# A change to a kernel

A Trainium2 kernel in raw Bass. Each change is traced through the code before it is run; then its result is given, and at the end why.

## The inputs

From the reference program:

~~~python
kernel_name = 'mk_sandwich_d2_jaxref_r8_576b14'
~~~

The reference program's inputs, by name, type and shape:

~~~text
L0_attn_x: float32 [8, 512, 128]
L0_attn_Wq: float32 [4, 128, 128]
L0_attn_bq: float32 [4, 128]
L0_attn_Wk: float32 [4, 128, 128]
L0_attn_bk: float32 [4, 128]
L0_attn_Wv: float32 [4, 128, 128]
L0_attn_bv: float32 [4, 128]
L0_attn_Wo: float32 [4, 128, 128]
L0_attn_bo: float32 [4, 128]
L0_attn_ln1_s: float32 [4, 128]
L0_attn_ln1_b: float32 [4, 128]
L0_attn_W1: float32 [4, 128, 512]
L0_attn_b1: float32 [4, 512]
L0_attn_W2: float32 [4, 512, 128]
L0_attn_b2: float32 [4, 128]
L0_attn_ln2_s: float32 [4, 128]
L0_attn_ln2_b: float32 [4, 128]
L0_ffn_ln_gamma: float32 [128]
L0_ffn_ln_beta: float32 [128]
L0_ffn_fc1_q: int32 [128, 512]
L0_ffn_fc1_scales: float32 [1, 512]
L0_ffn_fc1_bias: float32 [512]
L0_ffn_fc2_q: int32 [512, 128]
L0_ffn_fc2_scales: float32 [4, 128]
L0_ffn_fc2_bias: float32 [128]
L1_attn_W_r: float32 [128, 128]
L1_attn_W_i: float32 [128, 128]
L1_attn_lambd: float32 [128]
L1_ffn_w_gate: float32 [352, 128]
L1_ffn_w_up: float32 [352, 128]
L1_ffn_w_down: float32 [128, 352]
~~~

## The kernel

This version passes the check below. Parts that the changes do not touch are left out, as marked.

~~~python
from contextlib import ExitStack
import concourse.bass as bass
from concourse import mybir
ALU = mybir.AluOpType
ACT = mybir.ActivationFunctionType
AX = mybir.AxisListType
F32 = mybir.dt.float32
F32R = mybir.dt.float32r
I32 = mybir.dt.int32
ds = bass.ds
P = 128
NB = 8
S = 512
C = S // P
BLOCKS = 4
FF = 512
K = FF // P
INNER = 352
JW = [128, 128, 96]
QB = 16
XB = P // QB
HB = INNER // QB
EPS_IN, EPS = 1e-6, 1e-5
QSTEPS = 9
A_BQ, A_BK, A_BV, A_COLS = 384, 385, 386, 387
B_W1, B_W2 = P, P + FF
B_BO, B_S1, B_C1, B_B1, B_B2, B_S2, B_C2, B_COLS = 1152, 1153, 1154, 1155, 1159, 1160, 1161, 1162
LN_BLOCKS = NB
PAIRS = NB // 2
LN_FFN = 0
LN_SCAN = LN_FFN + 4 * PAIRS
LN_OUT = NB + 2 * NB * BLOCKS
def sandwich(nc, x, wa, wb, wri, vecs, q1, q2, s1, s2, b2, wgu, wd, out):
    with ExitStack() as ctx:
        def sb(name, shape, dt=F32):
            return ctx.enter_context(nc.sbuf_tensor(name, shape, dt))
        def sem(name):
            return ctx.enter_context(nc.semaphore(name))
# ... lines 39 to 84 left out
        r1 = sb("r1", [P, S])
        n1 = sb("n1", [P, S])
        x1T = [sb(f"x1T{p}", [P, S]) for p in range(2)]
        hS = [sb(f"hS{p}", [P, S]) for p in range(2)]
        fS = sb("fS", [P, S])
        r2 = sb("r2", [P, S])
        n2 = sb("n2", [P, S])
        cp = [sb(f"cp{p}", [P, S]) for p in range(2)]
        nrm = [n1, r2]
        nrd = [x1T[0], x1T[1]]
        xn1 = [sb(f"xn1_{p}", [P, S]) for p in range(2)]
# ... lines 96 to 117 left out
        bank = [ctx.enter_context(nc.psum_tensor(f"bank{n}", [P, S], F32)) for n in range(8)]
        names = """waits_passed wa_in wb_in wri_in vec_in ffn_in fp4_in out_sent
            ident_ready const_ready zero_ready
            stats_read stats_ready var_ready rstd_ready norm_done r_turned x_turned xT_ready
            wri_turned wri_ready
            bias1_ready bias_ready k_done q_done v_done kneg_done qneg_done kexp_done qexp_done
# ... lines 124 to 134 left out
        def tok(ap):
            return ap.rearrange("p (c d) -> p c d", c=C)
        def row(t, b):
            return t[:, ds(b * S, S)]
        def wait(eng, name, value):
            eng.wait_ge(s[name], value)
            eng.sem_inc(s["waits_passed"], 1)
        def blocked(t, blocks):
            return t[:, 0:blocks * QB].rearrange("p (n e) -> p n e", e=QB)
        def spread(t, blocks):
            return t[:, 0:blocks].unsqueeze(2).broadcast_to([P, blocks, QB])
        block = ctx.enter_context(nc.Block())
        @block.sync
        def _(sp):
# ... lines 149 to 165 left out
            sp.dma_start(wd_sb[:], wd).then_inc(s["fp4_in"], 16)
            with sp.Fori(1, BLOCKS) as i:
                sp.wait_ge(s["vT_ready"], i * NB)
                sp.dma_start(wa_sb[:], wa[ds(i, 1)].rearrange("o p n -> (o p) n")).then_inc(s["wa_in"], 16)
                sp.wait_ge(s["xT_ready"], i * NB + NB)
                sp.dma_start(wb_sb[:], wb[ds(i, 1)].rearrange("o p n -> (o p) n")).then_inc(s["wb_in"], 16)
            with sp.Fori(0, NB) as b:
                sp.wait_ge(s["o_added"], b + 1)
                sp.dma_start(out[ds(b, 1)].rearrange("o (c p) d -> p (o c) d", p=P),
# ... lines 175 to 177 left out
        def _(pool):
# ... lines 179 to 187 left out
            def inv_std(n, slot, eps):
                wait(pool, "stats_ready", n + 1)
                pool.tensor_scalar(ve[:, slot, :], mv[:, slot, :, 1], eps, None, ALU.add).then_inc(s["var_ready"], 1)
                pool.wait_ge(s["var_ready"], n + 1)
                pool.tensor_tensor(rstd[:, slot, :], ve[:, slot, :], nhalf, ALU.pow).then_inc(s["rstd_ready"], 1)
            def inv_std2(m, g):
                wait(pool, "pstats_ready", m + 1)
                pool.tensor_scalar(pve[:, g, :], pmv[:, g, :, 1], EPS, None, ALU.add).then_inc(s["pvar_ready"], 1)
                pool.wait_ge(s["pvar_ready"], m + 1)
                pool.tensor_tensor(prs[:, g, :], pve[:, g, :], nhalf2[:], ALU.pow).then_inc(s["prstd_ready"], 1)
            def add_to_res(done, signal, src, b):
                wait(pool, done, b + 1)
                pool.tensor_tensor(row(res, b), row(res, b), src[:], ALU.add).then_inc(s[signal], 1)
            with pool.Fori(0, NB // 2) as it:
                for p in range(2):
                    inv_std(2 * it + p, p, EPS)
            pool.wait_ge(s["ffn_in"], 80)
            pool.tensor_scalar(w1f[:], q1_sb[:], -128.0, None, ALU.add).then_inc(s["w1f_step"], 1)
            pool.tensor_scalar(w2f[:], q2_sb[:], -128.0, None, ALU.add).then_inc(s["w1f_step"], 1)
            pool.wait_ge(s["w1f_step"], 2)
            pool.tensor_tensor(w1f[:], w1f[:], s1_sb[:], ALU.mult).then_inc(s["w1f_step"], 1)
            pool.tensor_tensor(w2f[:], w2f[:], s2_sb[:], ALU.mult).then_inc(s["w1f_step"], 1)
            pool.tensor_scalar(b2h[:], b2h[:], 0.5, None, ALU.mult).then_inc(s["w1f_step"], 1)
            pool.wait_ge(s["w1f_step"], 5)
            def sum1(t, b):
                wait(pool, "g2_done", t + 1)
                pool.tensor_tensor(r1[:], a1[:], row(xT, b), ALU.add).then_inc(s["sum1_done"], 1)
            def sum2(t, par):
                pool.wait_ge(s["fg_done"], t + 1)
                pool.tensor_tensor(r2[:], fS[:], x1T[par][:], ALU.add).then_inc(s["sum2_done"], 1)
            with pool.Fori(0, BLOCKS) as i:
                t0, n0 = i * NB, i * (2 * NB) + LN_BLOCKS
                w1 = wb_sb[:, B_W1:B_W1 + FF]
                wait(pool, "wb_in", i * 16 + 16)
                pool.tensor_copy(w1h[:], w1).then_inc(s["w1h_ready"], 1)
                pool.wait_ge(s["w1h_ready"], i + 1)
                pool.tensor_tensor(w1l[:], w1, w1h[:].bitcast(F32), ALU.subtract).then_inc(s["w1l_ready"], 1)
                sum1(t0, 0)
                inv_std(n0, 1, EPS_IN)
                sum1(t0 + 1, 1)
                def step(b, par, ln, prev=True, nxt=True, nxt2=True):
                    if prev:
                        sum2(t0 + b - 1, 1 - par)
                    if nxt:
                        inv_std(ln, 1, EPS_IN)
                    if prev:
                        inv_std(ln + int(nxt), 0, EPS_IN)
                    if nxt2:
                        sum1(t0 + b + 2, b + 2)
                step(0, 0, n0 + 1, prev=False)
                with pool.Fori(0, NB // 2 - 2) as j:
                    for u in range(2):
                        step(j * 2 + 1 + u, (1 + u) % 2, n0 + j * 4 + 2 + 2 * u)
                step(NB - 3, 1, n0 + 2 * NB - 6)
                step(NB - 2, 0, n0 + 2 * NB - 4, nxt2=False)
                step(NB - 1, 1, n0 + 2 * NB - 2, nxt=False, nxt2=False)
                sum2(t0 + NB - 1, 1)
                inv_std(n0 + 2 * NB - 1, 0, EPS_IN)
            def norm_of_norm(m, j):
                own = [0]
                def step(ins):
                    own[0] += 1
                    ins.then_inc(s["prs2_step"], 1)
                    wait(pool, "prs2_step", j * 5 + own[0])
                pool.wait_ge(s["prstd_ready"], m + 1)
                step(pool.tensor_tensor(prs2[:, 0, :], prs[:, 0, :], prs[:, 0, :], ALU.mult))
                step(pool.tensor_tensor(prs2[:, 0, :], prs2[:, 0, :], pmv[:, 0, :, 1], ALU.mult))
                step(pool.tensor_scalar(prs2[:, 0, :], prs2[:, 0, :], EPS, None, ALU.add))
                step(pool.tensor_tensor(prs2[:, 0, :], prs2[:, 0, :], nhalf2[:], ALU.pow))
                pool.tensor_tensor(prs2[:, 0, :], prs2[:, 0, :], prs[:, 0, :], ALU.mult).then_inc(s["prs2_step"], 1)
            def ffn_step(j, m, nxt=True, prev=True, body=True):
                if body:
                    for p in range(2):
                        pool.wait_ge(s["xn1_ready"], j * 2 + (p + 1))
                        if prev:
                            pool.wait_ge(s["rr_done"], j * 2 + (p - 1))
                        pool.tensor_tensor(tok(xnb[p][:]), tok(xn1[p][:]),
                                           b2h[:].unsqueeze(1).broadcast_to([P, C, P]), ALU.add)\
                            .then_inc(s["xnb_done"], 1)
                if nxt:
                    inv_std2(m, 0)
                if prev:
                    inv_std2(m + int(nxt), 1)
                if nxt:
                    for p in range(2):
                        add_to_res("a_normed", "a_added", nrm[p], j * 2 + (2 + p))
                if prev:
                    for p in range(2):
                        add_to_res("d_normed", "d_added", nrd[p], j * 2 + (p - 2))
                m = m + int(nxt) + int(prev)
                if nxt:
                    inv_std2(m, 0)
                    norm_of_norm(m, j + 1)
                if prev:
                    inv_std2(m + int(nxt), 1)
            ffn_step(-1, LN_FFN, prev=False, body=False)
            ffn_step(0, LN_FFN + 2, prev=False)
            with pool.Fori(1, PAIRS - 1) as j:
                ffn_step(j, j * 4 + LN_FFN)
            ffn_step(PAIRS - 1, LN_FFN + 4 * PAIRS - 4, nxt=False)
            ffn_step(PAIRS, LN_FFN + 4 * PAIRS - 2, nxt=False, body=False)
            def minus_mean(m, jx):
                pool.wait_ge(s["prstd_ready"], m + 1)
                pool.tensor_tensor(prs2[:, 1, :], prs[:, 1, :], pmv[:, 1, :, 0], ALU.mult)\
                    .then_inc(s["prs2_step"], 1)
                wait(pool, "prs2_step", jx * 2 + (5 * PAIRS + 1))
                pool.tensor_scalar(prs2[:, 1, :], prs2[:, 1, :], -1.0, None, ALU.mult).then_inc(s["prs2_step"], 1)
            def quant_tail(q, m, t, scale, dst, blocks):
                w = blocks * QB
                pool.wait_ge(s["quant_half"], q + 1)
                pool.tensor_tensor(t[:, 0:w], t[:, 0:w], m[:, 0:w], ALU.subtract)\
                    .then_inc(s["quant_sub"], 1)
                pool.wait_ge(s["quant_sub"], q + 1)
                pool.tensor_tensor(dst, blocked(t, blocks), spread(scale, blocks), ALU.mult)\
                    .then_inc(s["quant_done"], 1)
            def scan_step(j, m, prev=True, body=True):
                if body:
                    inv_std2(m, 0)
                if prev:
                    inv_std2(m + int(body), 1)
                    minus_mean(m + int(body), j - 1)
                if body:
                    for p in range(2):
                        add_to_res("s_normed", "s_added", nrm[p], j * 2 + p)
                if prev:
                    for p in range(2):
                        quant_tail(j * 2 + (p - 2), qmx[p], qtx[p], scl[p], blocked(xh[p], C * XB), C * XB)
            scan_step(0, LN_SCAN, prev=False)
            with pool.Fori(1, PAIRS) as j:
                scan_step(j, j * 2 + (LN_SCAN - 1))
            scan_step(PAIRS, LN_SCAN + 2 * PAIRS - 1, body=False)
            def out_norm(b, par):
                n = b + LN_OUT
                inv_std(n, par, EPS)
                pool.wait_ge(s["rstd_ready"], n + 1)
                pool.tensor_tensor(nmr[:, par, :], rstd[:, par, :], mv[:, par, :, 0], ALU.mult)\
                    .then_inc(s["nmr_step"], 1)
                wait(pool, "nmr_step", b * 2 + 1)
                pool.tensor_scalar(nmr[:, par, :], nmr[:, par, :], -1.0, None, ALU.mult).then_inc(s["nmr_step"], 1)
                add_to_res("o_normed", "o_added", nrm[par], b)
            def fp4_step(b, par, prev=True):
                quant_tail(b + NB, qm[par], qt[par], scl[par], hq[par].rearrange("p c (n e) -> p (c n) e", e=QB),
                           C * HB)
                if prev:
                    out_norm(b - 1, 1 - par)
            fp4_step(0, 0, prev=False)
            with pool.Fori(0, NB // 2 - 1) as j:
                for u in range(2):
                    fp4_step(j * 2 + (1 + u), 1 - u)
# ... lines 337 to 339 left out
        def _(act):
            act.wait_ge(s["wri_turned"], 1)
            act.activation(wriT[:].rearrange("p w d -> p (w d)"), bank[0][:, 0:2 * P], ACT.Identity)\
               .then_inc(s["wri_ready"], 1)
            with act.Fori(0, NB // 2) as it:
                for p in range(2):
                    wait(act, "x_turned", it * 2 + p + 1)
                    act.activation(row(xT, it * 2 + p), bank[6 + p][:], ACT.Identity).then_inc(s["xT_ready"], 1)
            act.wait_ge(s["const_ready"], 3)
            with act.Fori(0, BLOCKS) as i:
                t0, n0 = i * NB, i * (2 * NB) + LN_BLOCKS
                act.preload_act_table_set("natural_log_exp_and_others")
                act.wait_ge(s["bias_ready"], i + 1)
# ... lines 353 to 361 left out
                        act.activation(eQ[par], eQ[par], ACT.Exp, scale=-1.0).then_inc(s["qexp_done"], 1)
                    if late:
                        act.wait_ge(s["k_ready"], t0 + b)
                        act.activation(inv[1 - par], Q[1 - par], ACT.Ln, bias=eps_col[:],
                                       scale=ksum[:, 1 - par:2 - par]).then_inc(s["log_done"], 1)
                    if now:
                        act.wait_ge(s["kneg_done"], t0 + b + 1)
                        act.activation(eK[par], eK[par], ACT.Exp, scale=-1.0).then_inc(s["kexp_done"], 1)
                    if late:
                        act.wait_ge(s["log_done"], t0 + b)
                        act.activation(inv[1 - par], inv[1 - par], ACT.Exp, scale=-1.0)\
                           .then_inc(s["inv_done"], 1)
                exps(0, 0, True, False)
                with act.Fori(0, NB // 2 - 1) as j:
                    for u in range(2):
                        exps(j * 2 + 1 + u, (1 + u) % 2, True, True)
                exps(NB - 1, 1, True, True)
                exps(NB, 0, False, True)
                act.preload_act_table_set("gelu_apprx_tanh_and_others")
                act.wait_ge(s["wb_in"], i * 16 + 16)
                def gelu_a(b):
                    act.wait_ge(s["wo_done"], t0 + b + 1)
                    act.activation(a1[:], bank[0][:], ACT.Gelu_apprx_tanh, bias=wb_sb[:, B_BO:B_BO + 1])\
                       .then_inc(s["g1_done"], 1)
                def gelu_b(b):
                    act.wait_ge(s["g1_done"], t0 + b + 1)
                    act.activation(a1[:], a1[:], ACT.Gelu_apprx_tanh).then_inc(s["g2_done"], 1)
                def gelu_h(b, c):
                    act.wait_ge(s["h_done"], (t0 + b) * 4 + (c + 1))
                    act.activation(hS[c % 2][:], bank[1 + c % 2][:], ACT.Gelu_apprx_tanh,
                                   bias=wb_sb[:, B_B1 + c:B_B1 + c + 1]).then_inc(s["hg_done"], 1)
                def gelu_f(b):
                    act.wait_ge(s["f_done"], t0 + b + 1)
                    act.activation(fS[:], bank[3][:], ACT.Gelu_apprx_tanh, bias=wb_sb[:, B_B2:B_B2 + 1])\
                       .then_inc(s["fg_done"], 1)
                def scale1(n, par):
                    act.wait_ge(s["x_turned"], n + 1)
                    act.activation(x1T[par][:], bank[5][:], ACT.Identity, bias=wb_sb[:, B_C1:B_C1 + 1],
                                   scale=wb_sb[:, B_S1:B_S1 + 1]).then_inc(s["x1_ready"], 1)
                    act.activation(x1h[par][:], bank[5][:], ACT.Identity, bias=wb_sb[:, B_C1:B_C1 + 1],
                                   scale=wb_sb[:, B_S1:B_S1 + 1]).then_inc(s["x1h_ready"], 1)
                def scale2(n, b):
                    wait(act, "x_turned", n + 1)
                    act.activation(row(xT, b), bank[7][:], ACT.Identity, bias=wb_sb[:, B_C2:B_C2 + 1],
                                   scale=wb_sb[:, B_S2:B_S2 + 1]).then_inc(s["xT_ready"], 1)
                def step(b, par, ln, prev=True, nxt=True, nxt2=True):
                    if prev:
                        gelu_f(b - 1)
                    gelu_h(b, 0)
                    gelu_h(b, 1)
                    if nxt2:
                        gelu_a(b + 2)
                    gelu_h(b, 2)
                    if nxt2:
                        gelu_b(b + 2)
                    if nxt:
                        scale1(ln, 1 - par)
                    gelu_h(b, 3)
                    if prev:
                        scale2(ln + int(nxt), b - 1)
                gelu_a(0)
                gelu_b(0)
                scale1(n0, 0)
                gelu_a(1)
                gelu_b(1)
                step(0, 0, n0 + 1, prev=False)
                with act.Fori(0, NB // 2 - 2) as j:
                    for u in range(2):
                        step(j * 2 + 1 + u, (1 + u) % 2, n0 + j * 4 + 2 + 2 * u)
                step(NB - 3, 1, n0 + 2 * NB - 6)
                step(NB - 2, 0, n0 + 2 * NB - 4, nxt2=False)
                step(NB - 1, 1, n0 + 2 * NB - 2, nxt=False, nxt2=False)
                gelu_f(NB - 1)
                scale2(n0 + 2 * NB - 1, NB - 1)
            act.preload_act_table_set("silu_and_others")
            act.wait_ge(s["vec_in"], 16)
            act.wait_ge(s["xT_ready"], NB + NB * BLOCKS)
            def copy_x4(j):
                for p in range(2):
                    act.activation(cp[p][:], row(xT, j * 2 + p), ACT.Identity).then_inc(s["x4_copied"], 1)
            def scale_h(j):
                for p in range(2):
                    act.wait_ge(s["h_turned"], j * 2 + (p + 1))
                    act.activation(hT[p][:], bank[6 + p][:], ACT.Identity, bias=vec_sb[:, 1:2],
                                   scale=vec_sb[:, 0:1]).then_inc(s["hT_ready"], 1)
            def copy_xT(j):
                for p in range(2):
                    wait(act, "e_turned", j * 2 + (p + 1))
                    act.activation(row(xT, j * 2 + p), bank[6 + p][:], ACT.Identity).then_inc(s["xT_ready"], 1)
            def ffn_step(j, nxt=True, prev=True):
                if nxt:
                    copy_x4(j + 1)
                for p in range(2):
                    for k in range(K):
                        act.wait_ge(s["h_done"], j * 8 + (4 * NB * BLOCKS + 4 * p + k + 1))
                        act.activation(y[p][:, k, :], bank[k % 2][:], ACT.Silu,
                                       bias=vec_sb[:, 2 + k:3 + k]).then_inc(s["silu_done"], 1)
                if prev:
                    copy_xT(j - 1)
                if nxt:
                    scale_h(j + 1)
            copy_x4(0)
            scale_h(0)
            ffn_step(0, prev=False)
            with act.Fori(1, PAIRS - 1) as j:
                ffn_step(j)
            ffn_step(PAIRS - 1, nxt=False)
            copy_xT(PAIRS - 1)
            act.preload_act_table_set("natural_log_exp_and_others")
            act.activation(lam[:, 0:1], vec_sb[:, 6:7], ACT.Abs).then_inc(s["lam_step"], 1)
            act.wait_ge(s["lam_step"], 1)
            act.activation(lam[:, 1:2], lam[:, 0:1], ACT.Exp, scale=-1.0).then_inc(s["lam_step"], 1)
            act.wait_ge(s["lam_step"], 2)
            act.activation(lam[:, 2:3], lam[:, 1:2], ACT.Ln, bias=1.0).then_inc(s["lam_step"], 1)
            act.preload_act_table_set("exp_and_others")
            act.wait_ge(s["lamx_step"], 9)
            def gate(b):
                for g, t in enumerate((rT, iT)):
                    wait(act, "ri_done", b * 2 + (g + 1))
                    act.activation(row(t, b), bank[2 * (b % 2) + g][:], ACT.Tanh, scale=0.5)\
                       .then_inc(s["gates_done"], 1)
            def decay(b):
                act.wait_ge(s["gates_done"], 2 * b + 2)
                act.activation(row(vT, b), row(rT, b), ACT.Exp, bias=lam[:, 6:7], scale=lam[:, 6:7])\
                   .then_inc(s["decay_done"], 1)
                act.activation(row(rT, b), row(rT, b), ACT.Exp, bias=lam[:, 7:8], scale=lam[:, 7:8])\
                   .then_inc(s["decay_done"], 1)
# ... lines 489 to 505 left out
            def scan_step(j):
                wait(act, "prs2_step", j * 2 + 5 * PAIRS)
                for p in range(2):
                    for c in range(C):
                        k = p * C + c
                        last = act.activation(xn1[p][:, c * P:(c + 1) * P],
                                              res[:, ds(j * 2 * S + ((p - 2) * S + c * P), P)],
                                              ACT.Identity, bias=prs2[:, 1, k:k + 1], scale=prs[:, 1, k:k + 1])
                    last.then_inc(s["x_normed"], 1)
                for p in range(2):
                    wait(act, "x_turned2", j * 2 + (p - 1))
                    act.activation(row(xT, j * 2 + (p - 2)), bank[6 + p][:], ACT.Identity).then_inc(s["xq_ready"], 1)
            with act.Fori(1, PAIRS + 1) as j:
                scan_step(j)
            def copy_x(b, par):
                act.activation(hT[par][:], row(xT, b), ACT.Identity).then_inc(s["xh_copied"], 1)
            def gate_silu(b, cs):
                for c in cs:
                    act.wait_ge(s["g_done"], b * C + (c + 1))
                    act.activation(sg[c % 2][:], bank[c % 2][:, 0:INNER], ACT.Silu).then_inc(s["sg_done"], 1)
            def copy_h(b, par):
                for i in range(3):
                    act.wait_ge(s["t_turned"], b * 3 + (i + 1))
                    act.activation(hqT[i][0:JW[i], :], bank[4 + (par + i) % 2][0:JW[i], :], ACT.Identity)\
                       .then_inc(s["t_ready"], 1)
            def out_norm(b, par):
                wait(act, "nmr_step", b * 2 + 2)
                for c in range(C):
                    last = act.activation(nrm[par][:, c * P:(c + 1) * P], bank[6 + par][:, c * P:(c + 1) * P],
                                          ACT.Identity, bias=nmr[:, par, c:c + 1], scale=rstd[:, par, c:c + 1])
                last.then_inc(s["o_normed"], 1)
            def fp4_step(b, par, prev=True, prev2=True, nxt=True, nxt2=True):
                if nxt2:
                    copy_x(b + 2, par)
                if nxt:
                    gate_silu(b + 1, (2, 3))
                if prev:
                    copy_h(b - 1, 1 - par)
                if prev2:
                    out_norm(b - 2, par)
                if nxt2:
                    gate_silu(b + 2, (0, 1))
            act.wait_ge(s["xq_ready"], NB)
# ... lines 549 to 551 left out
            gate_silu(1, (0, 1))
            fp4_step(0, 0, prev=False, prev2=False)
            fp4_step(1, 1, prev2=False)
            with act.Fori(1, NB // 2 - 1) as j:
                for u in range(2):
                    fp4_step(j * 2 + u, u)
            fp4_step(NB - 2, 0, nxt2=False)
            fp4_step(NB - 1, 1, nxt=False, nxt2=False)
            fp4_step(NB, 0, nxt=False, nxt2=False)
            out_norm(NB - 1, 1)
        @block.tensor
        def _(pe):
            def turn(dst, src, signal):
                for c in range(C):
                    last = pe.transpose(dst[:, c * P:(c + 1) * P], src[:, c * P:(c + 1) * P], ident[:])
                last.then_inc(signal, 1)
# ... lines 568 to 570 left out
            pe.transpose(bank[0][:, P:2 * P], wri_sb[:, 1, :], ident[:]).then_inc(s["wri_turned"], 1)
            with pe.Fori(0, NB // 2) as it:
                for p in range(2):
                    pe.wait_ge(s["norm_done"], it * 2 + p + 1)
                    turn(bank[6 + p], xh[p], s["x_turned"])
            with pe.Fori(0, BLOCKS) as i:
                t0, n0 = i * NB, i * (2 * NB) + LN_BLOCKS
                pe.wait_ge(s["xT_ready"], t0 + NB)
                wait(pe, "wa_in", i * 16 + 16)
                def kqv(b, par):
                    pe.wait_ge(s["qkv_used"], t0 + b + 1)
                    xin = row(xT, b)
                    pe.matmul(bank[2 + par][:], wa_sb[:, 0:P], xin, start=True, stop=True).then_inc(s["q_done"], 1)
                    pe.matmul(bank[par][:], wa_sb[:, P:2 * P], xin, start=True, stop=True).then_inc(s["k_done"], 1)
                    pe.matmul(bank[4 + par][:], wa_sb[:, 2 * P:3 * P], xin, start=True, stop=True)\
                      .then_inc(s["v_done"], 1)
                with pe.Fori(0, NB // 2) as j:
                    for u in range(2):
                        kqv(j * 2 + u, u)
                pe.wait_ge(s["vT_ready"], t0 + NB)
                pe.wait_ge(s["wb_in"], i * 16 + 16)
                wait(pe, "w1l_ready", i + 1)
                def wo(b):
                    pe.matmul(bank[0][:], wb_sb[:, 0:P], row(vT, b), start=True, stop=True).then_inc(s["wo_done"], 1)
                def in1(t):
                    pe.wait_ge(s["sum1_done"], t + 1)
                    turn(bank[4], r1, s["r_turned"])
                def out1(n):
                    pe.wait_ge(s["norm_done"], n + 1)
                    turn(bank[5], n1, s["x_turned"])
                def in2(t):
                    pe.wait_ge(s["sum2_done"], t + 1)
                    turn(bank[6], r2, s["r_turned"])
                def out2(n):
                    pe.wait_ge(s["norm_done"], n + 1)
                    turn(bank[7], n2, s["x_turned"])
                def up(b, par, c):
                    if c == 0:
                        pe.wait_ge(s["x1l_ready"], t0 + b + 1)
                    hi, lo = (w[:, c * P:(c + 1) * P] for w in (w1h, w1l))
                    pe.matmul(bank[1 + c % 2][:], hi, x1h[par][:], start=True, stop=False)
                    pe.matmul(bank[1 + c % 2][:], hi, x1l[par][:], start=False, stop=False)
                    pe.matmul(bank[1 + c % 2][:], lo, x1h[par][:], start=False, stop=True).then_inc(s["h_done"], 1)
                def down(b, c, prev):
                    if c == 0 and prev:
                        pe.wait_ge(s["fg_done"], t0 + b)
                    pe.wait_ge(s["hg_done"], (t0 + b) * 4 + (c + 1))
                    mm = pe.matmul(bank[3][:], wb_sb[:, B_W2 + c * P:B_W2 + (c + 1) * P], hS[c % 2][:],
                                   start=(c == 0), stop=(c == K - 1))
                    if c == K - 1:
                        mm.then_inc(s["f_done"], 1)
                def step(b, par, ln, prev=True, nxt=True, nxt2=True):
                    if nxt:
                        in1(t0 + b + 1)
                    up(b, par, 0)
                    up(b, par, 1)
                    if nxt2:
                        wo(b + 2)
                    if prev:
                        in2(t0 + b - 1)
                    down(b, 0, prev)
                    up(b, par, 2)
                    down(b, 1, prev)
                    if nxt:
                        out1(ln)
                    up(b, par, 3)
                    down(b, 2, prev)
                    if prev:
                        out2(ln + int(nxt))
                    down(b, 3, prev)
                wo(0)
                in1(t0)
                wo(1)
                out1(n0)
                step(0, 0, n0 + 1, prev=False)
                with pe.Fori(0, NB // 2 - 2) as j:
                    for u in range(2):
                        step(j * 2 + 1 + u, (1 + u) % 2, n0 + j * 4 + 2 + 2 * u)
                step(NB - 3, 1, n0 + 2 * NB - 6)
                step(NB - 2, 0, n0 + 2 * NB - 4, nxt2=False)
                step(NB - 1, 1, n0 + 2 * NB - 2, nxt=False, nxt2=False)
                in2(t0 + NB - 1)
                out2(n0 + 2 * NB - 1)
            pe.wait_ge(s["xT_ready"], NB + NB * BLOCKS)
            pe.wait_ge(s["w1f_step"], 5)
            def in_a(j):
                for p in range(2):
                    pe.wait_ge(s["x4_copied"], j * 2 + (p + 1))
                    turn(bank[4 + p], cp[p], s["a_turned"])
            def out_h(j):
                for p in range(2):
                    pe.wait_ge(s["xh_ready"], j * 2 + (p + 1))
                    turn(bank[6 + p], xh[p], s["h_turned"])
            def out_e(j):
                for p in range(2):
                    pe.wait_ge(s["e_normed"], j * 2 + (p + 1))
                    turn(bank[6 + p], xe[p], s["e_turned"])
            def ffn_step(j, nxt=True, prev=True):
                if nxt:
                    in_a(j + 1)
                for p in range(2):
                    pe.wait_ge(s["hT_ready"], j * 2 + (p + 1))
                    for k in range(K):
                        if 4 * p + k >= 2:
                            pe.wait_ge(s["silu_done"], j * 8 + (4 * p + k - 1))
                        pe.matmul(bank[k % 2][:], w1f[:, k * P:(k + 1) * P], hT[p][:], start=True, stop=True)\
                          .then_inc(s["h_done"], 1)
                for p in range(2):
                    pe.wait_ge(s["silu_done"], j * 8 + (4 * p + 4))
                    if prev:
                        pe.wait_ge(s["rr_done"], j * 2 + (p - 1))
                    for c in range(C):
                        for k in range(K):
                            mm = pe.matmul(bank[2 + p][:, c * P:(c + 1) * P], y[p][:, k, c * P:(c + 1) * P],
                                           w2f[:, k, :], start=(k == 0), stop=(k == K - 1))
                    mm.then_inc(s["z_done"], 1)
                if prev:
                    out_e(j - 1)
                if nxt:
                    if prev:
                        wait(pe, "xT_ready", j * 2 + (NB + NB * BLOCKS))
                    out_h(j + 1)
            in_a(0)
            out_h(0)
            ffn_step(0, prev=False)
            with pe.Fori(1, PAIRS - 1) as j:
                ffn_step(j)
            ffn_step(PAIRS - 1, nxt=False)
            pe.wait_ge(s["xT_ready"], NB * BLOCKS + 2 * NB - 2)
            out_e(PAIRS - 1)
            pe.wait_ge(s["wri_ready"], 1)
            for b in range(NB):
                pe.wait_ge(s["xT_ready"], NB + NB * BLOCKS + b + 1)
                for g in range(2):
                    if b >= 2:
# ... lines 706 to 716 left out
            def in_s(j, prev=True):
                for p in range(2):
                    pe.wait_ge(s["scan_done"], j * 2 + (p + 1))
                    if prev:
                        pe.wait_ge(s["s_normed"], j * 2 + (p - 1))
                    turn(bank[4 + p], cp[p], s["s_turned"])
            def in_x(j):
                for p in range(2):
                    pe.wait_ge(s["quant_done"], j * 2 + (p + 1))
                    turn(bank[6 + p], xh[p], s["x_turned2"])
            in_s(0, prev=False)
            in_s(1)
            with pe.Fori(1, PAIRS - 1) as j:
                in_s(j + 1)
                in_x(j - 1)
            in_x(PAIRS - 2)
            in_x(PAIRS - 1)
            def gates(b, par, cs, first=False):
                if 0 in cs:
                    pe.wait_ge(s["xh_copied"], b + 1)
                for c in cs:
                    if not first or c >= 2:
                        pe.wait_ge(s["hb_done"], b * C + (c - 1))
                    for g in range(2):
                        mm = pe.matmul(bank[2 * g + c % 2][:, 0:INNER], hT[par][:, c * P:(c + 1) * P],
                                       wguT[:, g, :], start=True, stop=True)
                    mm.then_inc(s["g_done"], 1)
            def out(b, par):
# ... lines 745 to 757 left out
                mm.then_inc(s["o_done"], 1)
            def fp4_step(b, par, prev=True, nxt=True, nxt2=True):
                if nxt:
                    gates(b + 1, 1 - par, (2, 3))
                if prev:
                    out(b - 1, 1 - par)
                if nxt2:
                    gates(b + 2, par, (0, 1))
            pe.wait_ge(s["wq_ready"], 4)
# ... lines 767 to 770 left out
            fp4_step(1, 1)
            with pe.Fori(1, NB // 2 - 1) as j:
                for u in range(2):
                    fp4_step(j * 2 + u, u)
            fp4_step(NB - 2, 0, nxt2=False)
            fp4_step(NB - 1, 1, nxt=False, nxt2=False)
            fp4_step(NB, 0, nxt=False, nxt2=False)
        @block.vector
        def _(dve):
            for n in range(2):
                dve.memset(credit[:, n:n + 1], 0.0).then_inc(s["qkv_used"], 1)
            def stats(n, slot, src):
                for c in range(C):
                    last = dve.bn_stats(st[:, slot, c, :], src[:, c * P:(c + 1) * P])
                last.then_inc(s["stats_read"], 1)
                wait(dve, "stats_read", n + 1)
                for c in range(C):
                    last = dve.bn_aggr(mv[:, slot, c, :], st[:, slot, c, :])
                last.then_inc(s["stats_ready"], 1)
            def norm(n, slot, src, dst):
                dve.wait_ge(s["rstd_ready"], n + 1)
                for c in range(C):
                    last = dve.tensor_scalar(dst[:, c * P:(c + 1) * P], src[:, c * P:(c + 1) * P],
                                             mv[:, slot, c, 0:1], rstd[:, slot, c:c + 1], ALU.subtract, ALU.mult)
                last.then_inc(s["norm_done"], 1)
            def stats2(m, g, srcs, ready):
                for p in range(2):
                    if ready:
                        ready(p)
                    for c in range(C):
                        last = dve.bn_stats(pst[:, g, p * C + c, :], srcs[p][:, c * P:(c + 1) * P])
                last.then_inc(s["pstats_read"], 1)
                wait(dve, "pstats_read", m + 1)
                for k in range(2 * C):
                    last = dve.bn_aggr(pmv[:, g, k, :], pst[:, g, k, :])
                last.then_inc(s["pstats_ready"], 1)
            def norm2(g, srcs, dsts, signal, scale=prs):
                for p in range(2):
                    for c in range(C):
                        k = p * C + c
                        last = dve.tensor_scalar(dsts[p][:, c * P:(c + 1) * P], srcs[p][:, c * P:(c + 1) * P],
                                                 pmv[:, g, k, 0:1], scale[:, g, k:k + 1], ALU.subtract, ALU.mult)
                    last.then_inc(s[signal], 1)
            def quant(g, t, src, blocks, free=None, between=None, qm=qm, qt=qt, count="quant_step", per=QSTEPS - 2):
                w = blocks * QB
                step = [0]
                def own(ins):
                    step[0] += 1
                    ins.then_inc(s[count], 1)
                    dve.wait_ge(s[count], g * per + step[0])
                own(dve.tensor_reduce(amax[:, 0:blocks], src, AX.X, ALU.max, apply_absolute_value=True))
                if free:
# ... lines 823 to 831 left out
                own(dve.tensor_scalar(qm[t][:, 0:w], qm[t][:, 0:w], 1.0, 1.5 * 2 ** 22, ALU.max, ALU.mult))
                assert step[0] == QSTEPS - 2
                return dve.tensor_tensor(qt[t][:, 0:w], qx[:, 0:w], qm[t][:, 0:w], ALU.add)
            def quant_weights(g, dst, src, blocks):
                w = blocks * QB
                quant(g, 0, src, blocks, count="wquant_step", per=QSTEPS).then_inc(s["wquant_step"], 1)
                dve.wait_ge(s["wquant_step"], g * QSTEPS + QSTEPS - 1)
                dve.tensor_tensor(qx[:, 0:w], qt[0][:, 0:w], qm[0][:, 0:w], ALU.subtract).then_inc(s["wq_sub"], 1)
                dve.wait_ge(s["wq_sub"], g + 1)
                dve.tensor_tensor(dst, blocked(qx, blocks), spread(scl[0], blocks), ALU.mult)\
                   .then_inc(s["wquant_step"], 1)
            def first_norms(it, later):
                for p in range(2):
                    dve.wait_ge(x_in[it * 2 + p], 16)
                    stats(it * 2 + p, p, row(res, it * 2 + p))
                for p in range(2):
                    if later:
                        dve.wait_ge(s["xT_ready"], it * 2 + (p - 1))
                    norm(it * 2 + p, p, row(res, it * 2 + p), xh[p])
            for it in range(NB // 2):
                first_norms(it, it > 0)
            with dve.Fori(0, BLOCKS) as i:
                t0, n0 = i * NB, i * (2 * NB) + LN_BLOCKS
                dve.wait_ge(s["wa_in"], i * 16 + 16)
                dve.tensor_scalar(bias1[:], wa_sb[:, A_BQ:A_BK + 1], 1.0, None, ALU.add).then_inc(s["bias1_ready"], 1)
                dve.tensor_scalar(nbias[:], wa_sb[:, A_BQ:A_BK + 1], -1.0, None, ALU.mult).then_inc(s["bias_ready"], 1)
                dve.wait_ge(s["bias_ready"], i + 1)
                def attend(b, par, now, late):
                    if now:
                        dve.wait_ge(s["qexp_done"], t0 + b + 1)
                        dve.tensor_scalar(eQ[par], eQ[par], -1.0, 1.0, ALU.add, ALU.add)\
                           .then_inc(s["qround_done"], 1)
                        dve.wait_ge(s["qround_done"], t0 + b + 1)
                        dve.scalar_tensor_tensor(out=Q[par], in0=bank[2 + par][:], scalar=bias1[:, 0:1],
                                                 in1=eQ[par], op0=ALU.add, op1=ALU.max)
                        dve.wait_ge(s["kexp_done"], t0 + b + 1)
                        dve.scalar_tensor_tensor(out=Kf[par], in0=bank[par][:], scalar=bias1[:, 1:2], in1=eK[par],
                                                 op0=ALU.add, op1=ALU.max, accum_out=ksum[:, par:par + 1])\
                           .then_inc(s["k_ready"], 1)
                        dve.wait_ge(s["v_done"], t0 + b + 1)
                        dve.wait_ge(s["k_ready"], t0 + b + 1)
                        dve.scalar_tensor_tensor(out=Kf[par], in0=bank[4 + par][:], scalar=wa_sb[:, A_BV:A_BV + 1],
                                                 in1=Kf[par], op0=ALU.add, op1=ALU.mult,
                                                 accum_out=kv[:, par:par + 1]).then_inc(s["qkv_used"], 1)
                    if late:
                        dve.wait_ge(s["inv_done"], t0 + b)
                        dve.wait_ge(s["qkv_used"], t0 + b + 2)
                        dve.scalar_tensor_tensor(out=row(vT, b - 1), in0=Q[1 - par], scalar=kv[:, 1 - par:2 - par],
                                                 in1=inv[1 - par], op0=ALU.mult, op1=ALU.mult)\
                           .then_inc(s["vT_ready"], 1)
                attend(0, 0, True, False)
                with dve.Fori(0, NB // 2 - 1) as j:
                    for u in range(2):
                        attend(j * 2 + 1 + u, (1 + u) % 2, True, True)
                attend(NB - 1, 1, True, True)
                attend(NB, 0, False, True)
                def turned(n):
                    dve.wait_ge(s["r_turned"], n + (1 - LN_BLOCKS))
                def rest(r, par):
                    dve.wait_ge(s["x1h_ready"], t0 + r + 1)
                    dve.tensor_tensor(x1l[par][:], x1T[par][:], x1h[par][:].bitcast(F32), ALU.subtract)\
                       .then_inc(s["x1l_ready"], 1)
                def first(n, r):
                    turned(n)
                    stats(n, 1, bank[4])
                    norm(n, 1, bank[4], n1)
                    rest(r, r)
                def both(n, r, par):
                    turned(n)
                    stats(n, 1, bank[4])
                    turned(n + 1)
                    stats(n + 1, 0, bank[6])
                    norm(n, 1, bank[4], n1)
                    norm(n + 1, 0, bank[6], n2)
                    rest(r, par)
                def second(n):
                    turned(n)
                    stats(n, 0, bank[6])
                    norm(n, 0, bank[6], n2)
                first(n0, 0)
                first(n0 + 1, 1)
                with dve.Fori(0, NB // 2 - 1) as j:
                    for u in range(2):
                        both(n0 + j * 4 + (2 + 2 * u), j * 2 + (2 + u), u)
                second(n0 + 2 * NB - 2)
                second(n0 + 2 * NB - 1)
            def rows(j):
                return [row(res, j * 2 + p) for p in range(2)]
            def ffn_step(j, m, nxt=True, prev=True):
                if prev:
                    for p in range(2):
                        dve.wait_ge(s["z_done"], j * 2 + (p - 1))
                        dve.wait_ge(s["xnb_done"], j * 2 + (p - 1))
                        dve.scalar_tensor_tensor(out=rr[p][:], in0=bank[2 + p][:], scalar=0.5, in1=xnb[p][:],
                                                 op0=ALU.mult, op1=ALU.add).then_inc(s["rr_done"], 1)
                if nxt:
                    stats2(m, 0, bank[4:6], lambda p: dve.wait_ge(s["a_turned"], j * 2 + (p + 3)))
                if prev:
                    stats2(m + int(nxt), 1, rr, lambda p: wait(dve, "rr_done", j * 2 + (p - 1)))
                if nxt:
                    dve.wait_ge(s["prstd_ready"], m + 1)
                    norm2(0, bank[4:6], nrm, "a_normed")
                if prev:
                    dve.wait_ge(s["prstd_ready"], m + int(nxt) + 1)
                    norm2(1, rr, nrd, "d_normed")
                m = m + int(nxt) + int(prev)
                if nxt:
                    stats2(m, 0, rows(j + 1), lambda p: wait(dve, "a_added", j * 2 + (p + 3)))
                if prev:
                    stats2(m + int(nxt), 1, rows(j - 1), lambda p: wait(dve, "d_added", j * 2 + (p - 1)))
                if nxt:
                    if prev:
                        wait(dve, "xnb_done", j * 2 + 2)
                    elif j == 0:
                        dve.wait_ge(s["xnb_done"], 2)
                    wait(dve, "prstd_ready", m + 1)
                    norm2(0, rows(j + 1), xn1, "xn1_ready")
                    wait(dve, "prs2_step", j * 5 + 10)
                    norm2(0, rows(j + 1), xh, "xh_ready", prs2)
                if prev:
                    if not nxt:
                        dve.wait_ge(s["e_turned"], j * 2 - 2)
                    wait(dve, "prstd_ready", m + int(nxt) + 1)
                    norm2(1, rows(j - 1), xe, "e_normed")
            ffn_step(-1, LN_FFN, prev=False)
            ffn_step(0, LN_FFN + 2, prev=False)
            with dve.Fori(1, PAIRS - 1) as j:
                ffn_step(j, j * 4 + LN_FFN)
            ffn_step(PAIRS - 1, LN_FFN + 4 * PAIRS - 4, nxt=False)
            ffn_step(PAIRS, LN_FFN + 4 * PAIRS - 2, nxt=False)
            done = [0]
            def lx(ins):
                done[0] += 1
                ins.then_inc(s["lamx_step"], 1)
                dve.wait_ge(s["lamx_step"], done[0])
# ... lines 967 to 991 left out
            def scan(j):
                for p in range(2):
                    b = j * 2 + p
                    dve.wait_ge(s["root_done"], b + 1)
                    dve.tensor_tensor(row(rT, b), row(rT, b), row(iT, b), ALU.mult).then_inc(s["drive_done"], 1)
                for p in range(2):
                    b = j * 2 + p
                    dve.wait_ge(s["drive_done"], b + 1)
                    dve.tensor_tensor_scan(cp[p][:], row(vT, b), row(rT, b), 0.0, ALU.mult, ALU.add)\
                       .then_inc(s["scan_done"], 1)
            def quant_rows(q, p, src, blocks, free=None, **to):
                quant(q, p, src, blocks, free, **to).then_inc(s["quant_half"], 1)
            def scan_step(j, m, prev=True, body=True, nxt=True):
                if body:
                    stats2(m, 0, bank[4:6], lambda p: dve.wait_ge(s["s_turned"], j * 2 + (p + 1)))
                if prev:
                    stats2(m + int(body), 1, rows(j - 1), lambda p: wait(dve, "s_added", j * 2 + (p - 1)))
                if nxt:
                    scan(j + 1)
# ... lines 1011 to 1019 left out
            scan_step(0, LN_SCAN, prev=False)
            with dve.Fori(1, PAIRS - 1) as j:
                scan_step(j, j * 2 + (LN_SCAN - 1))
            scan_step(PAIRS - 1, LN_SCAN + 2 * PAIRS - 3, nxt=False)
            scan_step(PAIRS, LN_SCAN + 2 * PAIRS - 1, body=False, nxt=False)
            def gated(b, par, cs):
                for c in cs:
                    dve.wait_ge(s["sg_done"], b * C + (c + 1))
                    dve.tensor_tensor(hb[par][:, c, :], bank[2 + c % 2][:, 0:INNER], sg[c % 2][:], ALU.mult)\
                       .then_inc(s["hb_done"], 1)
            def out_stats(b, par):
                wait(dve, "o_done", b + 1)
                stats(b + LN_OUT, par, bank[6 + par])
            def fp4_step(b, par, prev=True, nxt=True):
                if nxt:
                    gated(b + 1, 1 - par, (0, 1))
                dve.wait_ge(s["hb_done"], b * C + C)
                quant_rows(b + NB, par, hb[par].rearrange("p c (n e) -> p (c n) e", e=QB), C * HB,
                           free=lambda: dve.wait_ge(s["quant_done"], b + (NB - 1)),
                           between=(lambda: gated(b + 1, 1 - par, (2, 3))) if nxt else None)
                if prev:
                    out_stats(b - 1, 1 - par)
            gated(0, 0, range(C))
            fp4_step(0, 0, prev=False)
            with dve.Fori(0, NB // 2 - 1) as j:
                for u in range(2):
                    fp4_step(j * 2 + (1 + u), 1 - u)
            fp4_step(NB - 1, 1, nxt=False)
            out_stats(NB - 1, 1)
def kernel(**inputs):
# ... lines 1050 to 1076 left out
    for name, v in arrays.items():
        v = np.ascontiguousarray(v)
        feeds[f"in_{name}"] = v
        args.append(nc.dram_tensor(f"in_{name}", v.shape, mybir.dt.from_np(v.dtype), kind="ExternalInput").ap())
    args.append(nc.dram_tensor("out_x", (NB, S, P), F32, kind="ExternalOutput").ap())
# ... lines 1082 to 1084 left out
~~~

## The check

Each version is built for the chip and then run in the instruction-level simulator with its race detector on. The run must end, and the outputs must be finite and agree with the reference within bounds. A version can fail by a data race, a semaphore race, a deadlock, NaN or inf, wrong values, a read of memory that it has not written, or a refusal by the build. The simulator fills memory that was never written with NaN and refuses most reads of bytes that still belong to an earlier tile. The race detector takes semaphore waits and drains, with what follows from them, as order. Queue order serves between TensorE's matmuls and transposes, except in the row-tile case below; on another engine it does not order a compute instruction's write after an earlier compute instruction's read, whatever the distance. It also counts as data races, when nothing orders them, two engines on one PSUM bank and 32-partition quadrant, reads included; two matmuls from different row tiles of one tiling mode into one bank and quadrant; and two Pool instructions in which different Q7 cores both read or both write the same 16 partitions, the cores being counted from each operand's start partition. A wait on an engine's compute instruction covers its earlier compute instructions. Most reads of SBUF or PSUM bytes last written under another tensor's name are refused, padding included.

## Change 1, to the kernel above

~~~diff
--- before.py
+++ after.py
@@ -230,10 +230,10 @@
                         sum2(t0 + b - 1, 1 - par)
                     if nxt:
                         inv_std(ln, 1, EPS_IN)
+                    if nxt2:
+                        sum1(t0 + b + 2, b + 2)
                     if prev:
                         inv_std(ln + int(nxt), 0, EPS_IN)
-                    if nxt2:
-                        sum1(t0 + b + 2, b + 2)
                 step(0, 0, n0 + 1, prev=False)
                 with pool.Fori(0, NB // 2 - 2) as j:
                     for u in range(2):
@@ -404,34 +404,34 @@
                     wait(act, "x_turned", n + 1)
                     act.activation(row(xT, b), bank[7][:], ACT.Identity, bias=wb_sb[:, B_C2:B_C2 + 1],
                                    scale=wb_sb[:, B_S2:B_S2 + 1]).then_inc(s["xT_ready"], 1)
-                def step(b, par, ln, prev=True, nxt=True, nxt2=True):
+                def step(b, par, ln, prev=True, prev2=True, nxt=True, nxt2=True):
                     if prev:
                         gelu_f(b - 1)
                     gelu_h(b, 0)
                     gelu_h(b, 1)
                     if nxt2:
                         gelu_a(b + 2)
+                        gelu_b(b + 2)
+                    if prev2:
+                        scale2(ln - 1, b - 2)
                     gelu_h(b, 2)
-                    if nxt2:
-                        gelu_b(b + 2)
                     if nxt:
                         scale1(ln, 1 - par)
                     gelu_h(b, 3)
-                    if prev:
-                        scale2(ln + int(nxt), b - 1)
                 gelu_a(0)
                 gelu_b(0)
                 scale1(n0, 0)
                 gelu_a(1)
                 gelu_b(1)
-                step(0, 0, n0 + 1, prev=False)
-                with act.Fori(0, NB // 2 - 2) as j:
+                step(0, 0, n0 + 1, prev=False, prev2=False)
+                step(1, 1, n0 + 2, prev2=False)
+                with act.Fori(1, NB // 2 - 1) as j:
                     for u in range(2):
-                        step(j * 2 + 1 + u, (1 + u) % 2, n0 + j * 4 + 2 + 2 * u)
-                step(NB - 3, 1, n0 + 2 * NB - 6)
+                        step(j * 2 + u, u, n0 + j * 4 + 2 * u)
                 step(NB - 2, 0, n0 + 2 * NB - 4, nxt2=False)
                 step(NB - 1, 1, n0 + 2 * NB - 2, nxt=False, nxt2=False)
                 gelu_f(NB - 1)
+                scale2(n0 + 2 * NB - 2, NB - 2)
                 scale2(n0 + 2 * NB - 1, NB - 1)
             act.preload_act_table_set("silu_and_others")
             act.wait_ge(s["vec_in"], 16)
@@ -619,37 +619,39 @@
                                    start=(c == 0), stop=(c == K - 1))
                     if c == K - 1:
                         mm.then_inc(s["f_done"], 1)
-                def step(b, par, ln, prev=True, nxt=True, nxt2=True):
+                def step(b, par, ln, prev=True, prev2=True, nxt=True, nxt2=True):
                     if nxt:
                         in1(t0 + b + 1)
                     up(b, par, 0)
                     up(b, par, 1)
                     if nxt2:
                         wo(b + 2)
+                    down(b, 0, prev)
+                    if prev2:
+                        out2(ln - 1)
                     if prev:
                         in2(t0 + b - 1)
-                    down(b, 0, prev)
                     up(b, par, 2)
-                    down(b, 1, prev)
                     if nxt:
                         out1(ln)
+                    down(b, 1, prev)
                     up(b, par, 3)
                     down(b, 2, prev)
-                    if prev:
-                        out2(ln + int(nxt))
                     down(b, 3, prev)
                 wo(0)
                 in1(t0)
                 wo(1)
                 out1(n0)
-                step(0, 0, n0 + 1, prev=False)
-                with pe.Fori(0, NB // 2 - 2) as j:
+                step(0, 0, n0 + 1, prev=False, prev2=False)
+                step(1, 1, n0 + 2, prev2=False)
+                with pe.Fori(1, NB // 2 - 1) as j:
                     for u in range(2):
-                        step(j * 2 + 1 + u, (1 + u) % 2, n0 + j * 4 + 2 + 2 * u)
-                step(NB - 3, 1, n0 + 2 * NB - 6)
+                        step(j * 2 + u, u, n0 + j * 4 + 2 * u)
                 step(NB - 2, 0, n0 + 2 * NB - 4, nxt2=False)
                 step(NB - 1, 1, n0 + 2 * NB - 2, nxt=False, nxt2=False)
+                out2(n0 + 2 * NB - 2)
                 in2(t0 + NB - 1)
+                wait(pe, "xT_ready", t0 + 2 * NB - 1)
                 out2(n0 + 2 * NB - 1)
             pe.wait_ge(s["xT_ready"], NB + NB * BLOCKS)
             pe.wait_ge(s["w1f_step"], 5)
@@ -896,13 +898,14 @@
                     stats(n, 1, bank[4])
                     norm(n, 1, bank[4], n1)
                     rest(r, r)
-                def both(n, r, par):
+                def both(n, r, par, prev=True):
                     turned(n)
                     stats(n, 1, bank[4])
+                    if prev:
+                        norm(n - 1, 0, bank[6], n2)
+                    norm(n, 1, bank[4], n1)
                     turned(n + 1)
                     stats(n + 1, 0, bank[6])
-                    norm(n, 1, bank[4], n1)
-                    norm(n + 1, 0, bank[6], n2)
                     rest(r, par)
                 def second(n):
                     turned(n)
@@ -910,9 +913,12 @@
                     norm(n, 0, bank[6], n2)
                 first(n0, 0)
                 first(n0 + 1, 1)
-                with dve.Fori(0, NB // 2 - 1) as j:
+                both(n0 + 2, 2, 0, prev=False)
+                both(n0 + 4, 3, 1)
+                with dve.Fori(2, NB // 2) as j:
                     for u in range(2):
-                        both(n0 + j * 4 + (2 + 2 * u), j * 2 + (2 + u), u)
+                        both(n0 + j * 4 + (2 * u - 2), j * 2 + u, u)
+                norm(n0 + 2 * NB - 3, 0, bank[6], n2)
                 second(n0 + 2 * NB - 2)
                 second(n0 + 2 * NB - 1)
             def rows(j):
~~~

### Trace

1. Hunks in diff order.
 - Pool `step`: `sum1(t0+b+2)` (r1, a1, xT, `sum1_done`) moves ahead of the slot 0 `inv_std` (ve, rstd).
 - ACT `step`: `gelu_b` directly follows `gelu_a`. `scale2` now serves block b-2 with `ln - 1`, between h1 and h2. b=1 is peeled and the loop runs j=1..2. Two `scale2` calls form the tail.
 - PE `step`: down0, `out2(ln-1)`, `in2(b-1)`, up2, out1, down1, up3. The tail is out2, in2, a new wait on `xT_ready`, out2. Banks 1, 2, 3, 5, 6, 7.
 - DVE `both`: `norm(n-1,0)` is deferred into the next call, with two calls peeled, loop j=2..3, and a loose norm at n0+13.

2. Numbering. PE turns into bank 4/6 go in1(0), in1(1), then per step b in1(b+1), in2(b-1), so `r_turned` n0+2b is in1(b+1) and n0+2b+1 is in2(b-1). DVE calls are both(n0+2,2,0), (n0+4,3,1), then j=2: (n0+6,4,0), (n0+8,5,1), and j=3: (n0+10,6,0), (n0+12,7,1). Stats therefore run n0..n0+15 in order. Norms run n0, n0+1, n0+2, n0+3, n0+4, ..., n0+12, n0+13, 14, 15, also in order. Pool gives n0+2b (slot 1) and n0+2b+1 (slot 0), then 14 and 15 in slot 0. The three agree.

3. `x_turned` order on PE: n0, n0+1 (b=0), n0+2 (b=1), and for b≥2 `out2(n0+2b-1)` then `out1(n0+2b)`. b=2 gives 3, 4; b=4 gives 7, 8; b=7 gives only 13; the tail gives 14, 15. ACT at b=2 takes scale2(n0+3, 0) then scale1(n0+4); at b=7 scale2(n0+13, 5); the tail takes blocks 6 and 7. The indices match.

4. Can DVE overwrite n2 while PE turns it? norm(n0+2b-1) writes n2 in both(n0+2b), and the earlier reader is out2(n0+2b-3) in PE step b-1. The preceding `both` waited `turned(n0+2b-1)`, which is in2(b-2) of step b-1, placed after that out2. At b=4 this is out2(n0+5) before in2(2). Norm 13 has in2(5) behind out2(11); norm 14 has in2(6) behind out2(13); norm 15 has in2(7) behind out2(14). Ordered in every case.

5. Bank 6: in2(b-1) overwrites what norm(n0+2b-1) reads. `out2(ln - 1)` just before it waits `norm_done` ≥ n0+2b, so the reads are over and no bank collision arises. In the tail, out2(n0+14) precedes in2(7).

6. Bank 7: out2 in step b against scale2(b-3) in ACT step b-1. `down(b, 0, prev)` waits `fg_done` ≥ t0+b, and gelu_f(b-1) follows that scale2 on ACT. For tail out2(n0+14), down(7,3) waits the fourth `hg_done` of block 7, after scale2(5). For out2(n0+15), the wait is t0+15: 8 initial increments, t0 earlier ones and blocks 0..6 make exactly 8+t0+7. It is reachable and covers scale2(6).

7. Banks 4 and 5. in1(b+1) follows out1 of block b, which waited its norm. out1(n0+2b) follows up(b,0), whose `x1l_ready` rests on `x1h_ready` of block b, the second bank 5 read. n1 is rewritten only after in1 of the same block, itself after the previous out1.

8. DVE and Pool same-engine reuse, where queue order does not cover a write after a read. In both(n), norm(n-1,0) reads mv slot 0, then stats(n+1,0) writes it. The `stats_read` wait between bn_stats and bn_aggr covers the norm. st slot 0 is rewritten after the wait inside stats(n,1). Pool ve and rstd slot 0 for n+1 wait `stats_ready` n+2, after norm(n-1,0), which had waited `rstd_ready` n. Slot 1 has norm(n,1) before stats(n+2,1). Stats 14 and 15 each follow the preceding slot 0 norm.

9. Does the moved sum1 spoil r1 or a1? sum1(b+2) follows inv_std(n0+2b), whose stats need in1(b+1), the last reader of r1. gelu_a(b+2) waits wo(b+2), which follows in1(b+1) and its `sum1_done`, so a1 is free. Bank 0 is protected by the same chain through `g2_done`. r2: sum2(b-1) still follows the slot 0 inv_std for in2(b-2).

10. fS lost a link, because scale2(b-2) no longer precedes gelu_f(b-1). gelu_f(b-1) waits `f_done`, from down(b-1,3) after in2(b-2), which waited `sum2_done` for block b-2. Closed; gelu_f(7) has in2(6) the same way. x1T: scale1(n0+2b) overwrites what sum2(b-1) read. out1(n0+2b) now comes after in2(b-1), which waited that sum. x1h and x1l of block b-1 were read by ups that precede that out1 on PE. The xT row b-2 was read by its sum1 long before its x_turned.

11. Hidden tiles and FFN banks. up2 follows down0 (`hg_done` 4b+1, bank 1), and up3 follows down1 (4b+2, bank 2). gelu_h 2 and 3 wait on those ups, so hS[0] and hS[1] have been consumed by down0 and down1. Next block's up0 and up1 follow down2 and down3. Bank 3 is guarded by `fg_done`.

12. Deadlock, step b=4. in1(5) needs sum1(5) from Pool step 3, which needs only g2 from ACT step 3. up0, up1, wo(6) proceed. ACT does f3, h0, h1, a6, b6. down0 runs. out2(n0+7) needs norm(n0+7): DVE has turned(n0+8)=in1(5), and rstd for n0+7 comes at the end of Pool step 3 from in2(2). in2(3) needs sum2(3) after f3. norm(n0+8) needs only Pool's first inv_std. out2 releases ACT scale2(2), up2 releases h2, out1 releases scale1, then rest(5). No cycle.

13. Deadlock at the ends. At b=1 no out2 is due: in2(0) needs sum2(0) from gelu_f(0), and both(n0+2, prev=False) then takes turned(n0+3). At b=2, out2(n0+3) needs both(n0+4), fed by in1(3). At b=7, norm(n0+13) is loose after both(n0+12), whose rest(7) needs scale1(n0+12) in step 6. Tail out2(n0+14) needs second(n0+14) from in2(6), with Pool inv 14 before sum2(7). in2(7) needs gelu_f(7), before ACT's tail scale2. The `xT_ready` wait needs scale2(6), fed by the out2 already issued. It ends.

14. Semaphore producers are unchanged and single-engine. The next attention phase waits `xT_ready` t0+NB, after all turns. No new tensor or operand form appears. The omitted lines do not touch these orders.

15. All links trace through. The riskiest new access is the deferred n2 write with its bank 6 read, closed by `turned(n + 1)` in the previous `both` and by `out2(ln - 1)` standing ahead of `in2`. The forecast is a pass.

Verdict before the run: it passes the check (chance of passing: 92 in 100).

### Result

The version passed the check.

## Why change 1 passed

A near version failed with a data race:

~~~text
PsumBankConflict: PSUM bank conflict (core 0): PE WRITE(bank7) and the earlier Activation READ(bank7) both use PSUM bank 7, partitions 0-31, and nothing orders them: the earlier instruction is Activation instruction #136 and engine PE is only synchronized with Activation instructions through #135.
Prior Instruction I-1166 : ACT Activation out=[dt.float32@xT_set+3072:[[4096, 128], [1, 512]]] in=[dt.float32@bank7_set:[[512, 128], [1, 512]], dt.float32@wb_sb_set+1161:[[1162, 128], [1, 1]], dt.float32@wb_sb_set+1160:[[1162, 128], [1, 1]], 0] func=ActivationFunctionType.Identity  update:S[xT_ready]++1
[cut]
~~~

From that version to this one:

~~~diff
--- before.py
+++ after.py
@@ -652,4 +652,5 @@
                 out2(n0 + 2 * NB - 2)
                 in2(t0 + NB - 1)
+                wait(pe, "xT_ready", t0 + 2 * NB - 1)
                 out2(n0 + 2 * NB - 1)
             pe.wait_ge(s["xT_ready"], NB + NB * BLOCKS)
~~~

The tightest place is the tail, where two `out2` turns both write bank 7. ACT now issues `gelu_f(NB - 1)`, then `scale2(n0 + 2 * NB - 2, NB - 2)`. The second `out2` waits `norm_done`, which reaches back through DVE, `in2(t0 + NB - 1)` and `sum2_done` to `fg_done`. That chain ends at `gelu_f(7)`, one ACT instruction before the `scale2` that still reads bank 7.

The near version lacks `wait(pe, "xT_ready", t0 + 2 * NB - 1)`. Its message names an ACT read of bank 7 writing `xT_set+3072`, which is row 6 (6 × 512), so `scale2` of block 6. PE is synchronized only through #135, likely `gelu_f(7)`, while the read is #136. The PE write is likely the last `out2`.

The added wait asks for t0+15: 8 initial increments, t0 from earlier layers and 7 from blocks 0 to 6. Only ACT raises `xT_ready`, so the count includes that read. It is reachable, because the first tail `out2` is already issued.

Before the change `scale2` of block 6 preceded `gelu_f(7)`, so the same chain covered it. The deciding rule, two engines on one bank and quadrant unordered, is in the check and the message. The Trainium skill's PSUM page calls this a hardware collision; no chip run is shown.

The trace in hindsight. The forecast was right. Step 6 decided it: the new wait is t0+15 and covers `scale2(6)`. The near run confirms that this wait was needed.

Step 12 is false twice. sum1(5) "needs only g2" omits that Pool issues sum2(2) and inv_std(n0+6) before it. "norm(n0+8) needs only Pool's first inv_std" omits sum2(3), ahead of that inv_std, and norm(n0+7), ahead on DVE. Neither makes a cycle.

Step 14's "single-engine" is false for `waits_passed`, which `wait` increments on PE, ACT, Pool and DVE; no printed line waits on it.

The pass settles the deadlock question in the simulator. Step 15 ranked bank 6 and n2 riskiest, while the near run shows bank 7 in the tail.

To carry over. When a PSUM read is moved later on its engine, check at each peeled tail whether the next writer's wait chain still ends at or after that read, or stops at an instruction now issued before it.
